# A change to a kernel

A Trainium2 kernel in raw Bass. Each change is traced through the code before it is run; then its result is given, and at the end why.

## The inputs

From the reference program:

~~~python
kernel_name = 'mk_adaln_ffn_d1_seqx_r8_fa4d2c'
_drawn_inputs = setup_inputs
def setup_inputs(seed: int=0):
    np.random.seed(seed)
    _w = jnp.asarray
    def _rec_inputs():
        import jax
        import jax.numpy as jnp
        _rk = jax.random.key(seed)
        x = -0.000125 + 0.9999 * jax.random.normal(jax.random.fold_in(_rk, 1), (128, 32, 512), jnp.float32)
        _lenS = 32 - jax.random.randint(jax.random.fold_in(_rk, 7), (128,), 0, max(1, 32 // 4) + 1, jnp.int32)
        _lenS2 = 32 - jax.random.randint(jax.random.fold_in(_rk, 8), (128,), 0, max(1, 32 // 4) + 1, jnp.int32)
        cond_128 = 0.0061147 + 1.02565 * jax.random.normal(jax.random.fold_in(_rk, 11), (128, 128), jnp.float32)
        fside_S_0 = -0.022604 + 0.987366 * jax.random.normal(jax.random.fold_in(_rk, 12), (32,), jnp.float32)
        return (x, cond_128, fside_S_0)
    x, cond_128, fside_S_0 = _rec_inputs()
    def _L0_cond_setup():
        import jax, jax.numpy as jnp
        import numpy as np
        from jax import lax
        N, C_IN, L = (32, 32, 512)
        C_OUT, K, GROUPS = (32, 9, 4)
        C_DIM, PAD, STRIDE = (128, 4, 1)
        key = jax.random.key(seed)
        k1, k2, k3, k4, k5 = jax.random.split(key, 5)
        x = jax.random.normal(k1, (N, C_IN, L), dtype=jnp.float32)
        c = jax.random.normal(k2, (N, C_DIM), dtype=jnp.float32)
        weight = jax.random.normal(k3, (C_OUT, C_IN // GROUPS, K), dtype=jnp.float32)
        c_weight = jax.random.normal(k4, (C_OUT, C_DIM), dtype=jnp.float32)
        bias = jax.random.normal(k5, (C_OUT,), dtype=jnp.float32)
        return {'x': x, 'c': c, 'weight': weight, 'c_weight': c_weight, 'bias': bias}
    _L0_cond_all = _L0_cond_setup()
    _L0_cond_in = {k: v for k, v in _L0_cond_all.items() if k in ('weight', 'c_weight')}
    del _L0_cond_all
    def _L0_ffn_setup():
        import jax, jax.numpy as jnp
        import numpy as np
        D = 512
        F = 1376
        B, S = (4, 256)
        key = jax.random.key(seed)
        k_x, k_g, k_u, k_d = jax.random.split(key, 4)
        scale = 0.02
        return {'x': jax.random.normal(k_x, (B, S, D), dtype=jnp.float32), 'W_gate': jax.random.normal(k_g, (F, D), dtype=jnp.float32) * scale, 'W_up': jax.random.normal(k_u, (F, D), dtype=jnp.float32) * scale, 'W_down': jax.random.normal(k_d, (D, F), dtype=jnp.float32) * scale}
    _L0_ffn_all = _L0_ffn_setup()
    _L0_ffn_in = {k: v for k, v in _L0_ffn_all.items() if k in ('W_gate', 'W_up', 'W_down')}
    del _L0_ffn_all
    return {'x': x, 'cond_128': cond_128, 'fside_S_0': fside_S_0, 'L0_cond_weight': _L0_cond_in['weight'], 'L0_cond_c_weight': _L0_cond_in['c_weight'], 'L0_ffn_W_gate': _L0_ffn_in['W_gate'], 'L0_ffn_W_up': _L0_ffn_in['W_up'], 'L0_ffn_W_down': _L0_ffn_in['W_down']}
def setup_inputs(seed=0):
    import zlib
    import numpy as np
    out = dict(_drawn_inputs(seed))
    spreads = {}
    factors = {}
    for name, (base, spread) in spreads.items():
        noise = np.random.default_rng([zlib.crc32(name.encode()), seed]).standard_normal(out[name].shape)
        drawn = base * np.exp(spread * noise) if base else spread * noise
        out[name] = jnp.asarray(drawn.astype(out[name].dtype))
    for name, factor in factors.items():
        out[name] = (out[name] * factor).astype(out[name].dtype)
    return out
~~~

## The kernel

This version passes the check below. Parts that the changes do not touch are left out, as marked.

~~~python
from contextlib import ExitStack
import concourse.bass as bass
from concourse import mybir
F32 = mybir.dt.float32
F32R = mybir.dt.float32r
BF16 = mybir.dt.bfloat16
ALU = mybir.AluOpType
ACT = mybir.ActivationFunctionType
P = 128
def adaln_ffn(nc, x, cond, bias, conv_w, ctx_w, w_gate, w_up, w_down, out):
    N, CH, L = x.shape
    _, CG, TAPS = conv_w.shape
    F = w_gate.shape[0]
    G = CH // CG
    PAD = TAPS // 2
    R = P // CG
    KC = L // P
    JJ = P // R
    WB = 4
    STEPS = L // R // WB
    TOK = WB * P
    OB = TOK // N
    FC = -(-F // P)
    HEAD_P = R - PAD
    HEAD0 = HEAD_P * CG
    HALO = TAPS - 1
    QN = HALO + R
    TB0 = (R - HALO) * CG
    ROW = L + PAD
    CPG = STEPS + 1
    LD = 16
# ... lines 32 to 48 left out
    NG = 3
    NNAT = 4
# ... lines 51 to 73 left out
    with ExitStack() as ctx:
        def sb(name, shape, dt=F32, stack=ctx):
            return stack.enter_context(nc.sbuf_tensor(name, shape, dt))
        def sem(name):
            return ctx.enter_context(nc.semaphore(name))
        saved = nc.dram_tensor("saved", [SAVED, P, TOK], F32, kind="Internal").ap()
        g_all = sb("g_all", [P, FC, 2, TOK])
        hc_hi = sb("hc_hi", [P, KINDS, 2, TOK], F32R)
        hc_lo = sb("hc_lo", [P, KINDS, 2, TOK], F32R)
        ring = sb("ring", [P, NS, TOK], F32R)
        with ExitStack() as early:
            x_gate = sb("x_gate", [P, KC, P], F32, early)
            t_all = sb("t_all", [P, 4, 2, P], F32, early)
            up1 = sb("up1", [P, TOK], F32R, early)
            reorder = sb("reorder", [P, P], F32, early)
        g_hi = sb("g_hi", [P, NG, TOK], F32R)
        g_lo = sb("g_lo", [P, NG, TOK], F32R)
        stage = sb("stage", [P, KC, CG, P])
        mix = sb("mix", [P, 5, TOK])
# ... lines 93 to 110 stand in the diff
        win_first = g_all[:, 3:3 + KC, :, :].rearrange("p i a t -> p i (a t)").rearrange("p i (w n) -> p i w n", w=JJ)
        s_first = {K_S1: g_all[:, 7, :, :], K_S2: g_all[:, 8, :, :], K_S3: g_all[:, 10, :, :], K_S4: g_all[:, 9, :, :]}
        blk_first = copy0.rearrange("n (b r c) -> n b r c", b=WB, r=R)
        res = g_all[:, 8:10, :, :].rearrange("p a b t -> p (a b) t")
        ctx_w_rep = res[:, 0, :].rearrange("d (g p o) -> d g p o", g=G, p=R)
# ... lines 116 to 118 left out
        conv_w_t = res[0:CG * TAPS, 1, 384:384 + 3 * CH // 2].bitcast(BF16).rearrange("k (a o) -> k a o", a=3)
        conv_w_nat = res[0:CH, 1, 432:432 + CG * TAPS]
        conv_w_rest = res[0:CG * TAPS, 2, 160:160 + 2 * CH].rearrange("k (a o) -> k a o", a=2)
        ones = res[0:1, 2, 256:256 + P]
        bias_row = res[0:1, 2, 384:384 + G * CG]
        bias_rep = res[0:1, 3, :].rearrange("a (g m) -> a g m", g=G)
        SEL_W = QN + R - 1
        select_f32 = res[0:CG * TAPS, 2, 0:CG * SEL_W // 2]
        select = select_f32.bitcast(BF16).rearrange("k (s c) -> k s c", c=CG)
        banks = [ctx.enter_context(nc.psum_tensor(f"bank{n}", [P, TOK], F32)) for n in range(8)]
        chain_ps = (banks[0], banks[1])
        second_ps, third_ps = banks[2], banks[3]
        xt_ps, conv_ps, gate_ps, up_ps = banks[4:8]
# ... lines 132 to 138 left out
        consts = sem("consts")
# ... lines 140 to 159 left out
        down_loaded = [sem(f"down_loaded{i}") for i in range(NDOWN)]
        down_turned = sem("down_turned")
        down_hi_done = sem("down_hi_done")
        down_made = sem("down_made")
        x_first_loaded = [sem(f"x_first_loaded{i}") for i in range(KC)]
# ... lines 165 to 170 stand in the diff
        t_lo_done = sem("t_lo_done")
        conv_done = sem("conv_done")
        conv_out = sem("conv_out")
        staged = [sem(f"staged{i}") for i in range(KC)]
        s_done = {k: sem(f"s_done{k}") for k in (K_S1, K_S2, K_S3, K_S4)}
# ... lines 176 to 210 left out
        def hc_part(part, kind, q):
            return by_channel(part[:, kind, q, :])
        STAGED = JJ * LD
        def res_at(tt):
            return g_all[:, tt, 0, :]
        def slot_w(s, part, q, w):
            at = (2 * part + q) * P
            return ring[:, s % NS, at:at + w]
        def up1_w(part, q, w):
            at = (2 * part + q) * P
            return up1[:, at:at + w]
        def up1_half(part, w):
            return up1[:, 2 * part * P:2 * (part + 1) * P].rearrange("p (q f) -> p q f", q=2)[:, :, 0:w]
        def slot_half(s, part, w):
            return ring[:, s % NS, 2 * part * P:2 * (part + 1) * P].rearrange("p (q f) -> p q f", q=2)[:, :, 0:w]
        def last_use(s):
            g, n = group_of(s), s - base(group_of(s))
            if n < PRODUCTS:
                f, kind = phase1[n]
                return product_done[kind], FC * g + f + 1
            f, late = (n - PRODUCTS) // 2 % FC, (n - PRODUCTS) // (2 * FC)
# ... lines 232 to 238 stand in the diff
            r0 = (k % 2) * WB * R
            copy(blocks(grp, k)[:, :, :, :], x_place(grp, k // 2)[:, :, r0:r0 + WB * R]
# ... lines 241 to 249 stand in the diff
        def xt(grp):
            return xt_first if grp == 0 else (xt_hi[:], xt_lo[:])
        def xt_bank(grp, k):
            return chain_ps[0] if grp == 0 and k % 2 == 1 else xt_ps
        def conv_bank(grp, k):
            return third_ps if grp == 0 and k % 2 == 0 else conv_ps
        def windows(grp, i):
            return win_first[:, i] if grp == 0 else win
        def terms(w_hi, w_lo, v_hi, v_lo):
            return ((w_hi, v_hi), (w_lo, v_hi), (w_hi, v_lo))
        def ahead(g, m):
# ... lines 261 to 263 left out
            return steps[n] if g + 1 < G and 0 <= n < len(steps) else (None, None)
        def stage_window(queue, grp, i, w):
            queue.dma_start(stage[w * R:(w + 1) * R, i, :, :].rearrange("r o n -> r (o n)"), windows(grp, i)[:, w, :]
                            ).then_inc(staged[i], LD)
        block = ctx.enter_context(nc.Block())
        @block.sync
# ... lines 270 to 279 stand in the diff
                             ).then_inc(x_first_loaded[i], LD)
            def load_nat(f):
                w = width(f)
                for kind in range(2):
                    if 2 * f + kind >= NNAT:
                        sp.wait_ge((gate_turned, up_turned)[kind], f - NNAT // 2 + 1)
                    sp.dma_start(w_nat[0:w, (2 * f + kind) % NNAT, 0:L], (w_gate, w_up)[kind][f * P:f * P + w, :]
                                 ).then_inc(nat_loaded[(2 * f + kind) % NNAT], LD)
            def load_down(f):
                w = width(f)
                if f >= NDOWN:
                    sp.wait_ge(down_turned, f - NDOWN + 1)
                else:
                    sp.wait_ge((gate_turned, up_turned)[f % 2], FC - 1 + f // 2)
                sp.dma_start(down_nat(f)[:, :, 0:w], w_down[:, f * P:f * P + w].rearrange("(q d) f -> d q f", d=P)
                             ).then_inc(down_loaded[f % NDOWN], LD)
            def save_slot(s):
                sp.dma_start(saved[saved_index(s)], ring[:, s % NS, :].bitcast(F32)).then_inc(slot_stored[s % NS], LD)
            def save_products(f):
                for kind in (0, 1, 6, 3, 2, 4, 5):
                    sp.wait_ge(w_made[kind], f + 1)
                    save_slot(product_at(0, f, kind))
            def save_down(f):
                sp.wait_ge(down_made, f + 1)
                for part in range(2):
                    save_slot(down_at(0, f, 0, part))
            def refill(s):
# ... lines 307 to 310 left out
                sp.wait_ge(used, count)
                if is_made(s):
                    sp.wait_ge(slot_stored[s % NS], LD * made_in_slot(s))
                if group_of(new) < 2:
                    first = saved_index(new)
                    sp.wait_ge(slot_stored[first % NS], LD * made_in_slot(first))
                sp.dma_start(ring[:, new % NS, :].bitcast(F32), saved[saved_index(new)]).then_inc(slot_loaded[new % NS], LD)
            def stage_step(grp, k):
                sp.wait_ge(conv_out, CPG * grp + k + 2)
                for w in range(k % 2 * WB, (k % 2 + 1) * WB):
                    stage_window(sp, grp, k // 2, w)
            def load_res(g, tt):
                sp.wait_ge(g_lo_done, UNITS * g + units(g).index((tt, 0)) + 1)
                sp.dma_start(res_at(tt), x[:, g * 2 * OB + tt, :]).then_inc(res_loaded[tt], LD)
            def store_y(g, half):
                for tt in range(half * OB, (half + 1) * OB):
                    sp.wait_ge(y_added, 2 * OB * g + tt + 1)
                    sp.dma_start(out[:, g * 2 * OB + tt, :], res_at(tt)).then_inc(y_stored[tt], LD)
            def stored(g):
                for tt in range(2 * OB):
                    sp.wait_ge(y_stored[tt], LD * (g + 1))
            sp.dma_start(conv_w_nat, conv_w.rearrange("o c k -> o (c k)")).then_inc(small_in, LD)
# ... lines 333 to 348 left out
            for g in range(G):
# ... lines 350 to 372 left out
                if g + 2 < G:
                    sp.wait_ge(x_turned, STEPS * (g + 2))
# ... lines 375 to 390 left out
            for tt in range(2 * OB):
                sp.wait_ge(y_stored[tt], LD * G)
        @block.gpsimd
        def _(pool):
            pool.memset(ident[:], 0.0).then_inc(consts, 1)
            pool.memset(select_f32, 0.0).then_inc(consts, 1)
            pool.memset(tb_hi[:, 0:TB0].bitcast(F32), 0.0).then_inc(consts, 1)
            pool.memset(tb_lo[:, 0:TB0].bitcast(F32), 0.0).then_inc(consts, 1)
            pool.memset(ones, 1.0).then_inc(consts, 1)
            pool.wait_ge(consts, 5)
            pool.affine_select(out=ident[:], in_=ident[:], compare_op=ALU.not_equal, fill=1.0, base=0,
                               pattern=[[-1, P]], channel_multiplier=1).then_inc(consts, 1)
            sel = select[:, R - 1:R - 1 + TAPS, :]
            pool.affine_select(out=sel, in_=sel, compare_op=ALU.not_equal, fill=1.0, base=0,
                               pattern=[[-1, TAPS], [-TAPS, CG]], channel_multiplier=1).then_inc(consts, 1)
            def block_x(grp, k):
                pool.wait_ge(x_first_loaded[k // 2], LD)
                if k > 1:
                    pool.wait_ge(x_turned, k - 1)
# ... lines 410 to 424 left out
            def mix_t_lo(f):
                w = width(f)
                for kind in (K_S3, RAW_B2):
                    s = product_at(0, f, kind)
# ... lines 429 to 434 stand in the diff
            pool.wait_ge(bias_loaded, LD)
            pool.tensor_copy(bias_rep.rearrange("a g (r o) -> a g r o", r=R),
                             bias_row.rearrange("a (g r o) -> a g r o", g=G, r=1).broadcast_to([1, G, R, CG])).then_inc(consts, 1)
            block_x(0, 1)
            block_x(0, 2)
            wrap(0)
            block_x(0, 3)
            block_x(0, 4)
            block_x(0, 5)
            block_x(0, 6)
# ... lines 445 to 450 stand in the diff
            mix_h_first(0)
            mix_h_first(1)
            for g in range(G):
                for f in range(FC):
                    if g == 0 and f + 2 < FC:
                        wrap(f + 2)
# ... lines 457 to 462 stand in the diff
                pe.wait_ge(consts, 7)
                pe.wait_ge(small_in, LD)
                pe.transpose(xt_ps[0:CG * TAPS, 0:CH], conv_w_nat, ident[0:CH, 0:CH]).then_inc(setup_t, 1)
            def turn_ctx():
# ... lines 467 to 469 left out
            def ctx_products(groups):
                pe.wait_ge(ctx_w_ready, 1)
                pe.wait_ge(cond_ready, 1)
                pe.wait_ge(consts, 8)
                if groups[0] > 0:
                    pe.wait_ge(t_lo_done, 1)
                for g in groups:
                    to = ctx_bank(g)[:, g * P:(g + 1) * P]
                    pe.matmul(to, ctx_w_rep[:, g, :, :], cond_t, start=True, stop=False)
                    mm = pe.matmul(to, bias_rep[:, g, :], ones, start=False, stop=True)
                mm.then_inc(ctx_mm, 1)
            def toep_products():
                pe.wait_ge(conv_w_ready, 1)
                for q in range(QN):
                    bank, at = (setup_a, setup_b)[q // (QN // 2)], (q % (QN // 2)) * CH
                    first = QN - 1 - q
                    for n in range(3):
                        mm = pe.matmul(bank[:, at:at + CH], select[:, first:first + R, :], conv_w_t[:, n, :],
                                       start=n == 0, stop=n == 2)
                mm.then_inc(toep_mm, 1)
            def turn_x(grp, k):
                if k == 0:
                    pe.wait_ge(x_blocked_first, 1)
                    pe.wait_ge(conv_w_ready, 1)
                else:
                    pe.wait_ge(x_blocked, k)
                if k > 1:
                    pe.wait_ge(xt_lo_done, k - 1)
                for b in range(WB):
                    mm = pe.transpose(xt_bank(grp, k)[:, b * P:(b + 1) * P], blocks(grp, k)[:, b, :, :], ident[:])
                mm.then_inc(x_turned, 1)
            def reorder_toep():
                pe.wait_ge(toep_done, 2)
                pe.wait_ge(consts, 9)
                pe.wait_ge(xt_lo_done, STEPS)
                pe.wait_ge(g_done[1], 1)
                for grp in range(1, G):
                    to = conv_ps if grp == G - 1 else xt_ps
                    at = (grp - 1) % 2 * QN * CG
                    mm = pe.matmul(to[:, at:at + QN * CG], reorder[:], toep[:, grp, :, :], start=True, stop=True)
                mm.then_inc(toep_mm, 1)
            def conv_head(grp):
                if grp > 1:
                    pe.wait_ge(y_added, 2 * OB * (grp - 1))
                pe.wait_ge(t_lo_done, grp + 1)
                pe.wait_ge(xt_lo_done, STEPS * grp + 1)
                if grp == 1:
# ... lines 517 to 524 stand in the diff
                if grp > 0 or k > 0:
                    pe.wait_ge(conv_out, CPG * grp + k + (grp > 0))
                at = xt_at(grp, k)
                for n, (t, v) in enumerate(terms(ta_hi, ta_lo, *xt(grp))):
                    pe.matmul(bank[:], t[:], v[:, at:at + WB * P], start=n == 0, stop=False)
                cols = (WB if k < STEPS - 1 else WB - 1) * P
                pe.wait_ge(xt_hi_done, STEPS * grp + min(k + 2, STEPS))
                pe.wait_ge(xt_lo_done, STEPS * grp + min(k + 2, STEPS))
                for n, (t, v) in enumerate(terms(tb_hi, tb_lo, *xt(grp))):
                    mm = pe.matmul(bank[:, 0:cols], t[:], v[:, at + P:at + P + cols], start=False, stop=n == 2)
                mm.then_inc(conv_done, 1)
            def turn_gate(f):
# ... lines 537 to 540 left out
                for i in range(KC):
                    mm = pe.transpose(gate_ps[:, i * P:i * P + w], w_nat[0:w, 2 * f % NNAT, PAD + i * P:PAD + (i + 1) * P], ident[0:w, 0:w])
                mm.then_inc(gate_turned, 1)
            def turn_up(f):
# ... lines 545 to 550 left out
                for i in range(KC):
                    mm = pe.transpose(up_ps[:, i * P:i * P + w], w_nat[0:w, (2 * f + 1) % NNAT, PAD + i * P:PAD + (i + 1) * P], ident[0:w, 0:w])
                mm.then_inc(up_turned, 1)
            def down_bank(f):
                return gate_ps if f == 0 else (second_ps, chain_ps[1])[f % 2]
            def turn_down(f):
# ... lines 557 to 566 left out
                for q in range(KC):
                    mm = pe.transpose(down_bank(f)[0:w, q * P:(q + 1) * P], down_nat(f)[:, q, 0:w], ident[:])
                mm.then_inc(down_turned, 1)
            def product(g, f, kind):
                n, w, s = FC * g + f, width(f), product_at(g, f, kind)
                bank = (chain_ps[f % 2], second_ps, chain_ps[f % 2], third_ps, chain_ps[f % 2], chain_ps[f % 2], third_ps)[kind]
# ... lines 573 to 606 left out
                for q in range(2):
                    if f == (1 if g == 0 else 0):
                        pe.wait_ge(hc_done[kind], hc_count(g, q, kind))
                    for t, (wt, hv) in enumerate(terms(slot_w(s, 0, q, w), slot_w(s, 1, q, w), hc_hi[:, kind, q, :], hc_lo[:, kind, q, :])):
                        mm = pe.matmul(bank[0:w, :], wt, hv, start=fresh and q == 0 and t == 0, stop=q == 1 and t == 2,
                                       skip_group_check=not fresh)
                mm.then_inc(product_done[kind], 1)
            def plain(operand, weights, bank, start, done=None):
                w = width(0)
                for q in range(2):
# ... lines 617 to 621 left out
                    for t, (wt, hv) in enumerate(terms(w_hi, w_lo, hc_hi[:, operand, q, :], hc_lo[:, operand, q, :])):
                        mm = pe.matmul(bank[0:w, :], wt, hv, start=start and q == 0 and t == 0, stop=not start and q == 1 and t == 2)
# ... lines 624 to 640 left out
            def down(g, m):
                f, half = units(g)[m]
# ... lines 643 to 650 left out
                if f == 0 and half == 0:
# ... lines 652 to 655 left out
                    if g + 1 < G:
                        pe.wait_ge(conv_out, CPG * (g + 2))
                        pe.wait_ge(xt_lo_done, STEPS * (g + 2))
# ... lines 659 to 664 left out
                for tt in range(OB):
                    at = slice(tt * P, (tt + 1) * P)
                    hi, lo = g_hi[0:w, u % NG, at], g_lo[0:w, u % NG, at]
                    for t, (gs, wd) in enumerate(((hi, wd_hi), (hi, wd_lo), (lo, wd_hi))):
                        mm = pe.matmul(acc(half, tt)[:], gs, wd, start=f == 0 and t == 0, stop=f == FC - 1 and t == 2)
                    if f == FC - 1 and tt < OB - 1:
                        mm.then_inc(y_done, 1)
                mm.then_inc(down_done, 1)
# ... lines 673 to 689 left out
            ctx_products(range(1, G))
# ... lines 691 to 695 left out
            for g in range(G):
                conv = g + 1 < G
                if g > 0:
                    product(g, 0, 0)
                for f in range(1 if g == 0 else 0, FC):
# ... lines 701 to 703 left out
                        turn_up(2)
                    if conv and k == 1:
                        conv_head(g + 1)
                    if g == 0 and k == 0:
                        reorder_toep()
# ... lines 709 to 716 stand in the diff
                        turn_gate(f + 2)
                    if f + 1 < FC:
                        product(g, f + 1, 0)
                    else:
                        if g == 0:
# ... lines 722 to 732 left out
        def _(act):
            def hi(dst, src):
                return act.activation(dst, src, ACT.Copy)
            def split_toep(grp):
                if grp == 0:
                    act.wait_ge(toep_done, 2)
                else:
                    act.wait_ge(conv_done, CPG * grp)
                if grp == 1:
                    act.wait_ge(toep_mm, 2)
# ... lines 743 to 750 stand in the diff
                act.wait_ge(x_turned, STEPS * grp + k + 1)
                at = xt_at(grp, k)
                last = hi(xt(grp)[0][:, at:at + WB * P], x_split_from(grp, k))
                if grp > 0 and k % 2 == 0 and k > 0:
                    last = hi(xt_hi[:, 2 * WB * P:], x_turn[:, 0:P])
                last.then_inc(xt_hi_done, 1)
# ... lines 757 to 761 left out
            def w_raw(f, kind, src):
                s = product_at(0, f, kind)
                take_slot(s)
                hi(slot_half(s, 0, width(f)), src).then_inc(w_hi_done, 1)
            def w_mixed(f, kind):
# ... lines 767 to 769 left out
                hi(slot_half(s, 0, width(f)), t_all[:, T_OF[kind], :, 0:width(f)]).then_inc(w_hi_done, 1)
            def prepare(f, part):
                w = width(f)
                if part == 0:
# ... lines 774 to 777 left out
                    hi(x_gate[:, :, 0:w], gate_ps[:].rearrange("p (i f) -> p i f", i=KC)[:, :, 0:w]).then_inc(gate_kept, 1)
# ... lines 779 to 792 left out
            def split_down(f):
# ... lines 794 to 797 left out
                bank = gate_ps if f == 0 else (second_ps, chain_ps[1])[f % 2]
                hi(ring[0:w, down_at(0, f, 0, 0) % NS, :], bank[0:w, :]).then_inc(down_hi_done, 1)
# ... lines 800 to 821 left out
            def copy_chain(n, f, kind):
                done, to, copied = {0: (product_done[0], copy0, copied0), 2: (product_done[2], copy2, copied2),
# ... lines 824 to 843 left out
            def split_g(g, m):
                f, half = units(g)[m]
# ... lines 846 to 854 left out
                hi(g_hi[0:w, u % NG, :], g_all[0:w, f, half, :]).then_inc(g_hi_done, 1)
            def keep_ctx(n, groups):
                act.wait_ge(ctx_mm, n + 1)
                hi(ctxb[:, groups, :], ctx_bank(n - 1)[:].rearrange("p (g n) -> p g n", g=G)[:, groups, :]).then_inc(ctx_done, 1)
# ... lines 859 to 861 left out
            act.wait_ge(consts, 7)
# ... lines 863 to 866 left out
            hi(toep[:, :, 0:QN // 2, :], setup_a[:, 0:QN // 2 * CH].rearrange("p (q g o) -> p g q o", g=G, o=CG)).then_inc(toep_done, 1)
# ... lines 868 to 870 left out
            hi(cond_t, gate_ps[:, 0:P]).then_inc(cond_ready, 1)
# ... lines 872 to 881 left out
            act.wait_ge(conv_out, CPG)
# ... lines 883 to 899 left out
            for g in range(G):
                conv = g + 1 < G
                if g > 0:
                    copy_chain(FC * g, 0, 0)
                for f in range(1 if g == 0 else 0, FC):
                    n, k = FC * g + f, f - lag(g)
                    more = g == 0 and f + 1 < FC
                    last = f == FC - 1
                    if more:
# ... lines 909 to 915 stand in the diff
                        if g == 0:
# ... lines 917 to 922 stand in the diff
                    if last:
                        split_g(g, 1)
                    if more:
                        prepare(f + 1, 1)
# ... lines 927 to 931 left out
                    if last and g == 0:
# ... lines 933 to 945 left out
        def _(dve):
            def lo(dst, src, hi_part):
                return dve.tensor_tensor(dst, src, hi_part.bitcast(F32), ALU.subtract)
            def copy_ctx_w():
                dve.wait_ge(ctx_mm, 1)
                dve.tensor_copy(ctx_w_rep, up_ps[:, 0:CH].rearrange("d (g a o) -> d g a o", g=G, a=1)
                                .broadcast_to([P, G, R, CG])).then_inc(ctx_w_ready, 1)
            def split_conv_w():
                dve.wait_ge(setup_t, 1)
                for n in range(3):
                    rest = xt_ps[0:CG * TAPS, 0:CH] if n == 0 else conv_w_rest[:, n - 1, :]
                    last = dve.tensor_copy(conv_w_t[:, n, :], rest)
                    if n < 2:
                        last.then_inc(setup_t, 1)
# ... lines 960 to 962 left out
                last.then_inc(conv_w_ready, 1)
            def read_toep():
                dve.wait_ge(toep_mm, 1)
                q0 = QN // 2
                dve.tensor_copy(toep[:, :, q0:QN, :], setup_b[:, 0:q0 * CH].rearrange("p (q g o) -> p g q o", g=G, o=CG)
                                ).then_inc(toep_done, 1)
            def split_toep(grp):
                if grp == 0:
                    dve.wait_ge(toep_done, 2)
                dve.wait_ge(t_hi_done, grp + 1)
                t = [part[:].rearrange("p (q o) -> p q o", o=CG) for part in (ta_lo, ta_hi, tb_lo, tb_hi)]
                if grp == 0:
                    q0 = QN // 2
                    in_bank = [part[:, 0:q0 * CH].rearrange("p (q g o) -> p g q o", g=G, o=CG)[:, grp, :, :] for part in (setup_a, setup_b)]
# ... lines 977 to 982 stand in the diff
            def turn_x(grp, k):
                dve.wait_ge(x_loaded, LD * CG * (KC * (grp - 1) + k // 2 + 1))
                if grp == 1 and k == 0:
# ... lines 986 to 993 stand in the diff
                last = lo(xt(grp)[1][:, at:at + WB * P], x_split_from(grp, k), xt(grp)[0][:, at:at + WB * P])
                if grp > 0 and k % 2 == 0 and k > 0:
                    last = lo(xt_lo[:, 2 * WB * P:], x_turn[:, 0:P], xt_hi[:, 2 * WB * P:])
                last.then_inc(xt_lo_done, 1)
            def w_lo(f, kind, src):
                s, w = product_at(0, f, kind), width(f)
                dve.wait_ge(w_hi_done, w_hi_count(f, kind))
                lo(slot_half(s, 1, w), src, slot_half(s, 0, w)).then_inc(w_made[kind], 1)
            def prepare(f, part):
                w = width(f)
                up = up_ps[:].rearrange("p (i f) -> p i f", i=KC)
                if part == 0:
                    w_lo(f, RAW_A1, x_gate[:, 0:2, 0:w])
                    w_lo(f, RAW_A2, x_gate[:, 2:4, 0:w])
                elif part == 1:
                    if f == 0:
                        dve.wait_ge(w_hi_done, w_hi_count(f, K_S4))
                        lo(up1_half(1, w), up[:, 0:2, 0:w], up1_half(0, w))
# ... lines 1012 to 1020 left out
            def split_down(f):
                w = width(f)
                dve.wait_ge(down_hi_done, f + 1)
                bank = gate_ps if f == 0 else (second_ps, chain_ps[1])[f % 2]
                lo(ring[0:w, down_at(0, f, 0, 1) % NS, :], bank[0:w, :], ring[0:w, down_at(0, f, 0, 0) % NS, :]).then_inc(down_made, 1)
# ... lines 1026 to 1031 stand in the diff
                i = k // 2
                if k % 2 == 0 and grp > 0:
                    dve.wait_ge(staged[(i - 1) % KC], STAGED * (grp if i == 0 else grp + 1))
                dve.wait_ge(conv_done, CPG * grp + k + 2)
                to = windows(grp, i)
                w0, n = (k % 2) * WB, WB if k < STEPS - 1 else WB - 1
                last = dve.tensor_tensor(to[:, w0:w0 + n, :], conv_bank(grp, k)[:, 0:n * P].rearrange("p (w n) -> p w n", w=n),
                                         ctxb[:, grp:grp + 1, :].broadcast_to([P, n, P]), ALU.add)
                if k == STEPS - 1:
                    dve.tensor_tensor(to[0:HEAD0, JJ - 1, :], conv_bank(grp, k)[0:HEAD0, n * P:(n + 1) * P],
# ... lines 1042 to 1047 stand in the diff
                s = {k: by_channel(s_first[k][:, q, :]) for k in s_first}
                if kind == K_S1:
                    dve.wait_ge(staged[q], STAGED)
                    dve.wait_ge(staged[2 + q], STAGED)
                    dve.tensor_tensor(s[K_S1], b1, b2, ALU.add).then_inc(s_done[K_S1], 1)
                elif kind == K_S2:
# ... lines 1054 to 1059 left out
            def mix_h(g, kind, q):
                a1, a2, b1, b2 = (staged_at(half, side, q) for half in range(2) for side in range(2))
                if kind == K_S1:
                    dve.wait_ge(staged[q], STAGED * (g + 1))
                    dve.wait_ge(hc_done[RAW_B2], hc_count(g, q))
                    dve.tensor_tensor(b2, b1, b2, ALU.add).then_inc(s_done[K_S1], 1)
                elif kind == K_S3:
                    dve.wait_ge(staged[q], STAGED * (g + 1))
# ... lines 1068 to 1077 left out
            def split_h(g, kind, q):
                dve.wait_ge(hc_hi_done[kind], hc_count(g, q, kind))
                lo(hc_part(hc_lo, kind, q), hc_source(g, kind, q), hc_part(hc_hi, kind, q)).then_inc(hc_done[kind], 1)
            def split_b1(q):
                dve.wait_ge(hc_hi_done[RAW_B1], q + 1)
                lo(hc_part(hc_lo, RAW_B1, q), staged_at(1, 0, q), hc_part(hc_hi, RAW_B1, q)).then_inc(hc_done[RAW_B1], 1)
            def first_gated(half):
# ... lines 1085 to 1088 left out
                dve.tensor_tensor(g_all[0:w, 0, half, :], up[0:w, :], act[0:w], ALU.mult).then_inc(g_done[half], 1)
            def gate_a(n, f):
# ... lines 1091 to 1094 left out
                dve.tensor_tensor(act_a[0:w], second_ps[0:w, :], copy0[0:w], ALU.add).then_inc(gate_a_done, 1)
            def up_b(n, f):
                dve.wait_ge(copied4, n)
                w = width(f)
                dve.tensor_tensor(copy4[0:w], third_ps[0:w, :], copy4[0:w], ALU.add).then_inc(up_b_done, 1)
# ... lines 1100 to 1115 left out
            def split_g(g, m):
                f, half = units(g)[m]
                w, u = width(f), UNITS * g + m
                dve.wait_ge(g_hi_done, u + 1)
                lo(g_lo[0:w, u % NG, :], g_all[0:w, f, half, :], g_hi[0:w, u % NG, :]).then_inc(g_lo_done, 1)
            def add_residual(g, half):
                for tt in range(OB):
                    at = half * OB + tt
                    dve.wait_ge(res_loaded[at], LD * (g + 1))
                    if tt < OB - 1:
                        dve.wait_ge(y_done, 2 * (OB - 1) * g + (OB - 1) * half + tt + 1)
                    else:
                        dve.wait_ge(down_done, UNITS * g + units(g).index((FC - 1, half)) + 1)
                    dve.tensor_tensor(res_at(at), acc(half, tt)[:], res_at(at), ALU.add).then_inc(y_added, 1)
# ... lines 1130 to 1162 left out
            first_gated(1)
            prepare(1, 2)
            for g in range(G):
                conv = g + 1 < G
                for f in range(1 if g == 0 else 0, FC):
# ... lines 1168 to 1174 stand in the diff
                        read_head(g + 1)
                    if more:
                        prepare(f + 1, 0)
                    if n == 1:
                        mix_h_first(K_S4, 0)
# ... lines 1180 to 1187 stand in the diff
                            split_down(0)
                    if n == 1:
                        split_h(0, K_S4, 0)
                        split_h(0, K_S4, 1)
                    if last:
                        split_g(g, 1)
# ... lines 1194 to 1204 stand in the diff
                for m in range(2, UNITS):
                    split_g(g, m)
                    if g == 0 and m < FC:
                        split_down(m)
                    step, kind = ahead(g, m)
                    for q in range(2):
                        if step == "split":
                            split_h(g + 1, kind, q)
                        elif step == "sum":
# ... lines 1214 to 1234 left out
~~~

## The check

Each version is built for the chip and then run in the instruction-level simulator with its race detector on. The run must end, and the outputs must be finite and agree with the reference within bounds. A version can fail by a data race, a semaphore race, a deadlock, NaN or inf, wrong values, a read of memory that it has not written, or a refusal by the build. The simulator fills memory that was never written with NaN and refuses most reads of bytes that still belong to an earlier tile.

## Change 1, to the kernel above

~~~diff
--- before.py
+++ after.py
@@ -93,18 +93,22 @@
         w_nat = sb("w_nat", [P, NNAT, ROW])
         xt_hi = sb("xt_hi", [P, (2 * WB + 1) * P], F32R)
         xt_lo = sb("xt_lo", [P, (2 * WB + 1) * P], F32R)
-        x_in = sb("x_in", [P, CG, P])
-        x_blk = sb("x_blk", [P, WB, R, CG])
+        x_in = sb("x_in", [P, CG, HALO + P + HALO])
+        x_turn = sb("x_turn", [P, 2 * WB * P])
         win = sb("win", [P, JJ, P])
         head = sb("head", [P, P])
         ctxb = sb("ctxb", [P, G, P])
         toep = sb("toep", [P, G, QN, CG])
-        ta_hi = sb("ta_hi", [P, P], F32R)
-        ta_lo = sb("ta_lo", [P, P], F32R)
-        tb_hi = sb("tb_hi", [P, P], F32R)
-        tb_lo = sb("tb_lo", [P, P], F32R)
+        conv_t = sb("conv_t", [P, 4 * P], F32R)
         ident = sb("ident", [P, P])
         copy0, copy2, copy4, act_a, act_b = (mix[:, n, :] for n in range(5))
+        x_blk = x_turn[:, 0:WB * P].rearrange("n (b r c) -> n b r c", b=WB, r=R)
+        ta_hi, ta_lo, tb_hi, tb_lo = (conv_t[:, n * P:(n + 1) * P] for n in range(4))
+        PAIRED = 1
+        HALF = P // 2
+        pair_even, pair_odd = conv_t[:, 0:P], conv_t[:, HALF:HALF + P]
+        def paired(grp):
+            return grp >= PAIRED
         def down_nat(f):
             return w_nat[:, (f + 2) % NDOWN, 0:L].rearrange("d (q f) -> d q f", q=KC)
         x_first = g_all[:, 0:KC - 1, :, :].rearrange("p i a t -> p i (a t)").rearrange("p i (c l) -> p i c l", c=CG)
@@ -165,6 +169,8 @@
         x_loaded = sem("x_loaded")
         x_blocked = sem("x_blocked")
         x_turned = sem("x_turned")
+        x_padded = sem("x_padded")
+        conv_lo_out = sem("conv_lo_out")
         xt_hi_done = sem("xt_hi_done")
         xt_lo_done = sem("xt_lo_done")
         t_hi_done = sem("t_hi_done")
@@ -232,7 +238,7 @@
             half = late if g == 0 else 1
             return down_done, UNITS * g + units(g).index((f, half)) + 1
         def x_place(grp, i):
-            return x_first[:, i - 1] if grp == 0 and i > 0 else x_in[:]
+            return x_first[:, i - 1] if grp == 0 and i > 0 else x_in[:, :, HALO:HALO + P]
         def blocks(grp, k):
             return blk_first if grp == 0 and k % 2 == 1 else x_blk
         def copy_block(copy, grp, k):
@@ -241,9 +247,8 @@
                  .rearrange("n c (b r) -> n b r c", r=R)).then_inc(x_blocked_first if grp == 0 and k == 0 else x_blocked, 1)
         QUAD = 32
         NB, CQ = P // QUAD, CG // (P // QUAD)
-        x_turn = x_blk[:, :, :, :].rearrange("n b r c -> n (b r c)")
         def x_split_from(grp, k):
-            return xt_bank(grp, k)[:] if grp == 0 else x_turn
+            return xt_bank(grp, k)[:] if grp == 0 else x_turn[:, 0:WB * P]
         def xt_at(grp, k):
             return (k if grp == 0 else k % 2) * WB * P
         xt_first = [part[:, K_S1:, :, :].rearrange("p k q t -> p (k q t)") for part in (hc_hi, hc_lo)]
@@ -270,10 +275,11 @@
         def _(sp):
             def load_x(grp, i):
                 if grp > 0:
+                    size = P + HALO if paired(grp) and i < KC - 1 else P
                     for quad in range(NB):
                         for c in range(CQ):
-                            sp.dma_start(x_in[quad * QUAD:(quad + 1) * QUAD, c::CQ, :],
-                                         x[:, grp * CG + quad * CQ + c, i * P:(i + 1) * P].rearrange("(b n) l -> n b l", b=NB)
+                            sp.dma_start(x_in[quad * QUAD:(quad + 1) * QUAD, c::CQ, HALO:HALO + size],
+                                         x[:, grp * CG + quad * CQ + c, i * P:i * P + size].rearrange("(b n) l -> n b l", b=NB)
                                          ).then_inc(x_loaded, LD)
                     return
                 sp.dma_start(x_place(grp, i), x[:, grp * CG:(grp + 1) * CG, i * P:(i + 1) * P]
@@ -429,6 +435,9 @@
                     pool.wait_ge(w_hi_done, w_hi_count(f, kind))
                     pool.tensor_tensor(slot_half(s, 1, w), t_all[:, T_OF[kind], :, 0:w], slot_half(s, 0, w).bitcast(F32),
                                        ALU.subtract).then_inc(w_made[kind], 1)
+            def pad_x(grp):
+                pool.wait_ge(x_turned, STEPS * grp + STEPS - 2)
+                pool.memset(x_in[:, :, HALO + P:], 0.0).then_inc(x_padded, 1)
             def mix_h_first(q):
                 pool.wait_ge(staged[q], STAGED)
                 pool.tensor_tensor(by_channel(s_first[K_S3][:, q, :]), staged_at(0, 0, q), staged_at(1, 0, q), ALU.subtract).then_inc(s_done[K_S3], 1)
@@ -445,6 +454,7 @@
             block_x(0, 7)
             pool.wait_ge(consts, 8)
             pool.tensor_copy(reorder[:].rearrange("p (m r) -> p m r", r=R), ident[:].rearrange("p (r m) -> p m r", r=R)).then_inc(consts, 1)
+            pool.memset(x_in[:, :, 0:HALO], 0.0).then_inc(consts, 1)
             wrap(1)
             mix_t(0)
             mix_t_lo(0)
@@ -457,6 +467,8 @@
                     if g == 0 and f + 1 < FC:
                         mix_t(f + 1)
                         mix_t_lo(f + 1)
+                    if g + 1 < G and paired(g + 1) and f == STEPS - 1:
+                        pad_x(g + 1)
         @block.tensor
         def _(pe):
             def turn_conv_w():
@@ -517,8 +529,19 @@
                     pe.wait_ge(g_done[1], 1)
                 elif grp > 1:
                     pe.wait_ge(conv_out, CPG * grp)
-                for n, (t, v) in enumerate(terms(tb_hi, tb_lo, *xt(grp))):
-                    mm = pe.matmul(conv_ps[:, 0:P], t[:], v[:, 0:P], start=n == 0, stop=n == 2)
+                if paired(grp):
+                    for n, v in enumerate(xt(grp)):
+                        mm = pe.matmul(conv_ps[:, 0:P], pair_odd, v[:, 2 * WB * P:], start=n == 0, stop=n == 1)
+                else:
+                    for n, (t, v) in enumerate(terms(tb_hi, tb_lo, *xt(grp))):
+                        mm = pe.matmul(conv_ps[:, 0:P], t[:], v[:, 0:P], start=n == 0, stop=n == 2)
+                mm.then_inc(conv_done, 1)
+            def paired_step(grp, k):
+                pe.wait_ge(xt_lo_done, STEPS * grp + k + 1)
+                pe.wait_ge(conv_out, CPG * grp + k + 1)
+                for half, (bank, t) in enumerate(((conv_ps, pair_even), (xt_ps, pair_odd))):
+                    for n, v in enumerate(xt(grp)):
+                        mm = pe.matmul(bank[:], t, v[:, half * WB * P:(half + 1) * WB * P], start=n == 0, stop=n == 1)
                 mm.then_inc(conv_done, 1)
             def conv_step(grp, k):
                 bank = conv_bank(grp, k)
@@ -709,8 +732,10 @@
                     if g == 0 and f == FC - 1:
                         turn_down(0)
                     product(g, f, 2)
+                    if conv and 1 <= k <= STEPS and paired(g + 1):
+                        paired_step(g + 1, k - 1)
                     product(g, f, 3)
-                    if conv and 1 <= k <= STEPS:
+                    if conv and 1 <= k <= STEPS and not paired(g + 1):
                         conv_step(g + 1, k - 1)
                     product(g, f, 4)
                     if g == 0 and f + 2 < FC:
@@ -743,8 +768,20 @@
                     hi(toep[:, 1:G - 1, :, :], xt_ps[:, 0:(G - 2) * QN * CG].rearrange("p (g q o) -> p g q o", g=G - 2, o=CG))
                     hi(toep[:, G - 1, :, :], conv_ps[:, 0:QN * CG].rearrange("p (q o) -> p q o", o=CG)).then_inc(toep_done, 1)
                     act.wait_ge(toep_done, 3)
+                if paired(grp):
+                    for at in (0, P):
+                        last = hi(conv_t[:, at:at + HALF], toep[:, grp:grp + 1, HALO:2 * HALO, :])
+                    last.then_inc(t_hi_done, 1)
+                    return
                 hi(ta_hi[:], toep[:, grp:grp + 1, HALO:QN, :])
                 hi(tb_hi[:, TB0:P], toep[:, grp:grp + 1, 0:HALO, :]).then_inc(t_hi_done, 1)
+            def split_pairs(grp, k):
+                act.wait_ge(conv_done, CPG * grp + (k + 1 if k > 0 else 0))
+                act.wait_ge(x_turned, STEPS * grp + k + 1)
+                last = hi(xt_hi[:, 0:2 * WB * P], x_turn[:])
+                if k == 0:
+                    last = hi(xt_hi[:, 2 * WB * P:], head[:])
+                last.then_inc(xt_hi_done, 1)
             def split_x(grp, k):
                 if grp > 0:
                     act.wait_ge(conv_done, CPG * grp + (k if k >= 2 else 0))
@@ -909,7 +946,7 @@
                         prepare(f + 1, 0)
                     if conv and k == 0:
                         split_toep(g + 1)
-                    if conv and 0 <= k < STEPS:
+                    if conv and 0 <= k < STEPS and not paired(g + 1):
                         split_x(g + 1, k)
                     if last:
                         split_g(g, 0)
@@ -917,6 +954,8 @@
                             split_down(0)
                     copy_chain(n, f, 2)
                     silu_a(n, f)
+                    if conv and 0 <= k < STEPS and paired(g + 1):
+                        split_pairs(g + 1, k)
                     if n == 1:
                         split_h(0, K_S4, 0)
                         split_h(0, K_S4, 1)
@@ -977,6 +1016,9 @@
                     lo(t[0][:, 0:q0 - HALO, :], in_bank[0][:, HALO:q0, :], t[1][:, 0:q0 - HALO, :])
                     lo(t[0][:, q0 - HALO:, :], in_bank[1][:, :, :], t[1][:, q0 - HALO:, :])
                     lo(t[2][:, R - HALO:, :], in_bank[0][:, 0:HALO, :], t[3][:, R - HALO:, :]).then_inc(t_lo_done, 1)
+                elif paired(grp):
+                    part = [conv_t[:, at:at + HALF].rearrange("p (q o) -> p q o", o=CG) for at in (0, HALF)]
+                    lo(part[1], toep[:, grp, HALO:2 * HALO, :], part[0]).then_inc(t_lo_done, 1)
                 else:
                     lo(t[0], toep[:, grp, HALO:QN, :], t[1])
                     lo(t[2][:, R - HALO:, :], toep[:, grp, 0:HALO, :], t[3][:, R - HALO:, :]).then_inc(t_lo_done, 1)
@@ -986,8 +1028,24 @@
                     dve.wait_ge(x_turned, STEPS)
                 else:
                     dve.wait_ge(xt_lo_done, STEPS * grp + k)
-                l0 = k % 2 * WB * R
-                dve.transpose(x_turn, x_in[:, :, l0:l0 + WB * R].rearrange("p m (w r) -> p w m r", r=R)).then_inc(x_turned, 1)
+                l0 = HALO + k % 2 * WB * R
+                if paired(grp):
+                    if k == 0:
+                        dve.wait_ge(consts, 10)
+                        dve.transpose(head[:], x_in[:, :, 0:R].rearrange("p m (w r) -> p w m r", r=R))
+                    if k == STEPS - 1:
+                        dve.wait_ge(x_padded, grp - PAIRED + 1)
+                for half in range(2 if paired(grp) else 1):
+                    at = l0 + half * HALO
+                    last = dve.transpose(x_turn[:, half * WB * P:(half + 1) * WB * P],
+                                         x_in[:, :, at:at + WB * R].rearrange("p m (w r) -> p w m r", r=R))
+                last.then_inc(x_turned, 1)
+            def split_pairs(grp, k):
+                dve.wait_ge(xt_hi_done, STEPS * grp + k + 1)
+                last = lo(xt_lo[:, 0:2 * WB * P], x_turn[:], xt_hi[:, 0:2 * WB * P])
+                if k == 0:
+                    last = lo(xt_lo[:, 2 * WB * P:], head[:], xt_hi[:, 2 * WB * P:])
+                last.then_inc(xt_lo_done, 1)
             def split_x(grp, k):
                 dve.wait_ge(xt_hi_done, STEPS * grp + k + 1)
                 at = xt_at(grp, k)
@@ -1026,6 +1084,12 @@
             def read_head(grp):
                 dve.wait_ge(ctx_done, 1 if grp == 0 else 2)
                 dve.wait_ge(conv_done, CPG * grp + 1)
+                if paired(grp):
+                    rows = slice(HEAD0 - HALF, HALF)
+                    dve.tensor_tensor(head[HEAD0:P, :], conv_ps[rows, 0:P], ctxb[rows, grp, :], ALU.add).then_inc(conv_lo_out, 1)
+                    dve.wait_ge(conv_lo_out, (2 * STEPS + 2) * (grp - PAIRED) + 1)
+                    dve.tensor_tensor(head[HEAD0:P, :], conv_ps[HEAD0:P, 0:P], head[HEAD0:P, :], ALU.add).then_inc(conv_out, 1)
+                    return
                 dve.tensor_tensor(head[HEAD0:P, :], conv_ps[HEAD0:P, 0:P], ctxb[HEAD0:P, grp, :],
                                   ALU.add).then_inc(conv_out, 1)
             def read_conv(grp, k):
@@ -1042,6 +1106,26 @@
                                       ctxb[0:HEAD0, grp, :], ALU.add)
                     dve.wait_ge(conv_out, CPG * grp + 1)
                     last = dve.tensor_copy(to[HEAD0:P, JJ - 1, :], head[HEAD0:P, :])
+                last.then_inc(conv_out, 1)
+            def read_pairs(grp, k):
+                i = k // 2
+                if k % 2 == 0:
+                    dve.wait_ge(staged[(i - 1) % KC], STAGED * (grp if i == 0 else grp + 1))
+                dve.wait_ge(conv_done, CPG * grp + k + 2)
+                lower, upper = slice(0, HALF), slice(HALF, P)
+                halves = ((conv_ps, lower, upper), (xt_ps, upper, lower))
+                w0 = k % 2 * WB
+                to = [windows(grp, i)[mine, w0:w0 + WB, :] for _, mine, _ in halves]
+                for n, (bank, mine, other) in enumerate(halves):
+                    dve.tensor_tensor(to[n], bank[other, :].rearrange("p (w n) -> p w n", w=WB),
+                                      ctxb[other, grp:grp + 1, :].broadcast_to([HALF, WB, P]), ALU.add).then_inc(conv_lo_out, 1)
+                for n, (bank, mine, other) in enumerate(halves):
+                    dve.wait_ge(conv_lo_out, (2 * STEPS + 2) * (grp - PAIRED) + 2 * k + n + 2)
+                    last = dve.tensor_tensor(to[n], bank[mine, :].rearrange("p (w n) -> p w n", w=WB), to[n], ALU.add)
+                if k == STEPS - 1:
+                    last.then_inc(conv_lo_out, 1)
+                    dve.wait_ge(conv_lo_out, (2 * STEPS + 2) * (grp - PAIRED + 1))
+                    last = dve.tensor_copy(windows(grp, i)[HEAD0:P, JJ - 1, :], head[HEAD0:P, :])
                 last.then_inc(conv_out, 1)
             def mix_h_first(kind, q):
                 a1, a2, b1, b2 = (staged_at(half, side, q) for half in range(2) for side in range(2))
@@ -1168,7 +1252,7 @@
                     n, k = FC * g + f, f - lag(g)
                     more = g == 0 and f + 1 < FC
                     last = f == FC - 1
-                    if conv and 0 <= k < STEPS:
+                    if conv and 0 <= k < STEPS and (k == 0 or not paired(g + 1)):
                         turn_x(g + 1, k)
                     gate_a(n, f)
                     if conv and k == 1:
@@ -1180,8 +1264,10 @@
                         mix_h_first(K_S4, 1)
                     if conv and k == 0:
                         split_toep(g + 1)
+                    if conv and 1 <= k <= STEPS and paired(g + 1):
+                        read_pairs(g + 1, k - 1)
                     if conv and 0 <= k < STEPS:
-                        split_x(g + 1, k)
+                        (split_pairs if paired(g + 1) else split_x)(g + 1, k)
                     if last:
                         split_g(g, 0)
                         if g == 0:
@@ -1194,11 +1280,13 @@
                     if more:
                         prepare(f + 1, 1)
                         prepare(f + 1, 2)
-                    if conv and 1 <= k <= STEPS:
+                    if conv and 1 <= k <= STEPS and not paired(g + 1):
                         read_conv(g + 1, k - 1)
                     up_b(n, f)
                     if last and g == 0:
                         split_down(1)
+                    if conv and 0 <= k < STEPS - 1 and paired(g + 1):
+                        turn_x(g + 1, k + 1)
                     up_a(n, f)
                     gated(n, f, 1)
                     gated(n, f, 0)
~~~

### Trace

1. Hunks in order.
- Allocations: `x_in` is 144 wide, `x_turn` is 2·WB·P wide with `x_blk` as a view of it, and `conv_t` replaces four T tiles. `pair_even` and `pair_odd` are new views.
- Semaphores: `x_padded`, `conv_lo_out`.
- `x_place`, `x_split_from`: shifted and narrowed views.
- SP `load_x`: `size` is 136 for chunks 0..2 and 128 for chunk 3.
- Pool: `pad_x`, a memset of `x_in[:, :, 0:HALO]` (consts 10), and the call at f == 7.
- PE: `conv_head` paired branch, `paired_step` on `conv_ps` and `xt_ps`, placed after product 2.
- ACT: `split_toep` paired branch, `split_pairs`, placed after `silu_a`.
- DVE: `split_toep`, `turn_x`, `split_pairs`, `read_head`, `read_pairs`, and their places in the loop.

2. Constants: CG=8, TAPS=9, R=16, WB=4, STEPS=8, HALO=8, QN=24, CPG=9, HEAD0=96, FC=11, G=4. Groups 1..3 are paired.

3. Does it fit? In bytes per partition, with seven kinds: g_all 45056, hc 57344, g_hi/g_lo 12288 (over the 8704 of `early`), stage 16384, mix 10240, w_nat 8256, xt 9216, x_in 4608, x_turn 4096, win 4096, head 512, ctxb 2048, toep 3072, conv_t 2048, ident 512. The sum is 179776. About 208 KiB is usable per the Trainium skill, "SBUF", so about 33,000 are left for a ring of NS·2048. The old total was 2560 lower, which allowed NS ≤ 17 (about 35,600 left gives 17.4). NS is in a left-out line: 16 gives 212544 and fits, while 17 would not. The printed lines show no overflow.

4. Is the Toeplitz algebra right? `select` gives tap = 8 + r − q. Columns q = 8..15 give m = 0..7 with tap r − m, which needs inputs m..m+8, all within one 16-row window. A window shifted by 8 gives m = 8..15 with the same weights. `conv_t` holds hi at 0:64, lo at 64:128 and hi at 128:192. So `pair_even` = [hi, lo] and `pair_odd` = [lo, hi]. The even result sits in rows 0:64 plus its lo share in 64:128, and the odd result the other way round. `halves` says exactly that, and `ctxb` repeats every 8 rows, so reading it at `other` is right.

5. Head: `x_in[:, :, 0:16]` is eight zeros and x[0..7]. With `pair_odd`, upper row 64+8m' is output −4+m'; outputs 0..3 are rows 96..127, and the lo share is in rows 32..63. `rows = slice(HEAD0 - HALF, HALF)` is 32:64. Correct.

6. Transposes: k even reads columns 8:72 and 16:80; k odd reads 72:136 and 80:144. Chunk 2 reads HBM to 256+136 = 392, within 512. The first term of channel order is unchanged by the longer row: the 32×32 blocks still walk (m, r) of one window. In chunk 3, k=7 reads 136:144, which `pad_x` zeroes.

7. Who orders the pad? `pad_x` waits `x_turned` 8·grp+6, so steps 0..5 have read chunk 2 and its DMA landed. The chunk 3 DMA writes 8:136, disjoint bytes. Step 6 reads up to column 80. Step 7 waits `x_padded` grp. The next group's load follows `x_turned, STEPS * (g + 2)`. The zero prefix is behind `consts, 10`: 5+2+1+1+1 = 10. No DMA writes columns 0:8.

8. Can `pad_x` deadlock the Pool? In g=0 it comes after `mix_t_lo(8)`. `x_turned` 14 arrives at k=5 of DVE. k=8 must occur by f=10, so lag(0) ≤ 2 and k=5 is at f ≤ 7, where only weights up to f+1 = 8 are needed. `x_padded` is needed at k=6, after `up_b`. If lag were 1, Pool must finish f=8's mixing, which asks for ACT's `prepare(8, ...)`. DVE's own `prepare(8, 1)` and `(8, 2)` precede that point. Part of ACT's order is left out; no cycle shows.

9. `conv_t` reuse: ACT waits `conv_done` 9·grp before writing 0:64 and 128:192. DVE waits `t_hi_done` before writing 64:128. PE waits `t_lo_done` grp+1. The tb memsets at 256:320 and 384:448 touch only group 0 columns.

10. Counters for grp=1: head gives `conv_done` 10 and `conv_out` 10. `paired_step(0)` waits `conv_out` 10 and `xt_lo_done` 9, then gives `conv_done` 11. `read_pairs(0)` waits 11 and gives `conv_out` 11. Step 7 waits `conv_out` 17, gives `conv_done` 18, and the reader gives `conv_out` 18 = CPG·2. ACT `split_pairs(1)` waits `conv_done` 11, so step 0 has finished with `xt_hi`; k=0 waits 9.

11. `conv_lo_out`: head 1, step k adds 2k+2 and 2k+3, and the last extra is 18 = 2·STEPS+2. Waits are 1, 2k+n+2 and 18; for grp=2 the base is 18. They agree. Each read-after-write on DVE between the two adds has its wait, as the Trainium skill, "VectorE: DVE Perf Modes", demands. The head copy follows wait 18, incremented by a later instruction than the head add.

12. Does `xt_ps` collide? Its group 0 and reorder contents are evacuated before `t_lo_done` 2, which `conv_head(1)` awaits. `down` awaits `conv_out` 9(g+2); `conv_head` for grp>1 awaits `y_added` 8(grp−1). PE order covers `paired_step`. PE and DVE alternate on both banks through `conv_done` and `conv_out`.

13. `x_turn` and `head`: `turn_x(k)` waits `xt_lo_done` 8·grp+k, and that implies `xt_hi_done`, so both readers of the previous step are finished. The head matmul precedes `read_head`, which overwrites head rows 96:128 after `conv_done` has shown both splits complete.

14. Iteration order: PE issues product 2 and then `paired_step(k-1)`. DVE waits for it in `read_pairs(k-1)` after `gate_a` and `prepare(f+1, 0)`. ACT passes `copy_chain(2)` and `silu_a` first. At k=1, `conv_head`, `read_head` and `paired_step` come in that order. The early `turn_x(k+1)` needs `x_loaded` sooner; SP's loop is partly left out, but the load depends on `turn_x` of the preceding iteration.

15. Legality: each new `tensor_tensor` has one PSUM input and one SBUF input on equal start partitions. Output starts are 0, 64 or 96. Matmuls write 512 columns or fewer, with start and stop per bank. Pool touches only SBUF.

16. No fault follows from the printed lines. The riskiest new access is step 7's read of columns 136:144, closed by `dve.wait_ge(x_padded, grp - PAIRED + 1)`. The residual risks are SP's unseen order and the ring size. The forecast is a pass.

Verdict before the run: it passes the check (chance of passing: 80 in 100).

### Result

The version passed the check. It also gave the right result on a Trainium2 chip.

## Why change 1 passed

A near version failed with a data race:

~~~text
RaceCondition: Single-core race (core 0)
WRITE(win) without proper synchronization with prior op WRITE(win) which is DVE instruction #228, but this WRITE is only synchronized with DVE instructions through #226.
Prior Instruction I-8176 : DVE TensorTensor wait:S[conv_lo_out]>=17 out=[dt.float32@win_set+66048:[[1024, 64], [1, 512]]] in=[dt.float32@bank4_set+32768:[[512, 64], [1, 512]], dt.float32@win_set+66048:[[1024, 64], [1, 512]]] op=AluOpType.add 
Current Instruction I-8177 : DVE TensorCopy out=[dt.float32@win_set+99200:[[1024, 32], [1, 128]]] in=[dt.float32@head_set+12288:[[128, 32], [1, 128]]]  update:S[conv_out]++1
~~~

From that version to this one:

~~~diff
--- before.py
+++ after.py
@@ -1088,5 +1088,5 @@
                     rows = slice(HEAD0 - HALF, HALF)
                     dve.tensor_tensor(head[HEAD0:P, :], conv_ps[rows, 0:P], ctxb[rows, grp, :], ALU.add).then_inc(conv_lo_out, 1)
-                    dve.wait_ge(conv_lo_out, (2 * STEPS + 1) * (grp - PAIRED) + 1)
+                    dve.wait_ge(conv_lo_out, (2 * STEPS + 2) * (grp - PAIRED) + 1)
                     dve.tensor_tensor(head[HEAD0:P, :], conv_ps[HEAD0:P, 0:P], head[HEAD0:P, :], ALU.add).then_inc(conv_out, 1)
                     return
@@ -1121,7 +1121,9 @@
                                       ctxb[other, grp:grp + 1, :].broadcast_to([HALF, WB, P]), ALU.add).then_inc(conv_lo_out, 1)
                 for n, (bank, mine, other) in enumerate(halves):
-                    dve.wait_ge(conv_lo_out, (2 * STEPS + 1) * (grp - PAIRED) + 2 * k + n + 2)
+                    dve.wait_ge(conv_lo_out, (2 * STEPS + 2) * (grp - PAIRED) + 2 * k + n + 2)
                     last = dve.tensor_tensor(to[n], bank[mine, :].rearrange("p (w n) -> p w n", w=WB), to[n], ALU.add)
                 if k == STEPS - 1:
+                    last.then_inc(conv_lo_out, 1)
+                    dve.wait_ge(conv_lo_out, (2 * STEPS + 2) * (grp - PAIRED + 1))
                     last = dve.tensor_copy(windows(grp, i)[HEAD0:P, JJ - 1, :], head[HEAD0:P, :])
                 last.then_inc(conv_out, 1)
~~~

In the last step of a paired group, three DVE instructions write the same `win` bytes in turn. The first add with n = 1 writes rows 64 to 127 of windows 4 to 7, and the second add, which waits for it, writes them again. Then `dve.tensor_copy(windows(grp, i)[HEAD0:P, JJ - 1, :], head[HEAD0:P, :])` must overwrite rows 96 to 127 of window 7.

The near version had no signal between them. Its message names the pair: the add writes `win_set+66048` (64·1024 + 512) and waits for `conv_lo_out` 17. The copy writes `win_set+99200` (96·1024 + 896) and carries no wait. The copy was synchronized with DVE only through #226, while the add is #228. The rule comes from the message: a later DVE write to the same bytes needs proper synchronization with the earlier one, here a wait that covers it, despite the shared queue.

Here `last.then_inc(conv_lo_out, 1)` signals that add. `dve.wait_ge(conv_lo_out, (2 * STEPS + 2) * (grp - PAIRED + 1))` holds the copy until 18, 36 or 54. Each group now adds 1 + 16 + 1 = 18. Both bases therefore had to change from `2 * STEPS + 1` to `2 * STEPS + 2`; with the old base, waits of groups 2 and 3 would be met one or two increments early (not run).

The trace in hindsight. Step 11 decided it: its counts 1, 2k+n+2 and 18 are right. It names read-after-write and the head copy's source, however, not the overwrite of `win` that the wait protects, and step 16 ranks the pad highest.

False: step 8, "`x_turned` 14 arrives at k=5 of DVE"; the early `turn_x(g + 1, k + 1)` gives 14 at k=4. Step 13, "`turn_x(k)` waits `xt_lo_done` 8·grp+k"; for grp 1, k 0 it waits `x_turned` 8. Step 15, "each new `tensor_tensor` has one PSUM input"; those of `split_pairs` and the paired `split_toep` read SBUF only.

Steps 3, 8 and 14 rested on left-out lines (ring size, lag and ACT order, SP order). The pass settles space and deadlock in this build.

To carry over. When a step writes a whole block and a copy on the same engine then overwrites part of it, check for a wait covering the first write; if a signal is added for it, recount every per-group base of that semaphore.
